# A change to a kernel

A Trainium2 kernel in raw Bass. Each change is traced through the code before it is run; then its result is given, and at the end why.

## The inputs

The reference program's inputs, by name, type and shape:

~~~text
L0_attn_x: float32 [8, 512, 256]
L0_attn_Wq: float32 [256, 256]
L0_attn_bq: float32 [256]
L0_attn_Wk: float32 [256, 256]
L0_attn_bk: float32 [256]
L0_attn_Wv: float32 [256, 256]
L0_attn_bv: float32 [256]
L0_attn_Wo: float32 [256, 256]
L0_attn_bo: float32 [256]
L0_ffn_w_gate: int32 [768, 256]
L0_ffn_w_up: int32 [768, 256]
L0_ffn_w_down: int32 [256, 768]
L1_attn_Wq: float32 [1024, 256]
L1_attn_Wk: float32 [1024, 256]
L1_attn_Wv: float32 [1024, 256]
L1_attn_Wo: float32 [256, 1024]
L1_ffn_W_r: float32 [256, 256]
L1_ffn_W_k: float32 [256, 256]
L1_ffn_W_v: float32 [256, 256]
L1_ffn_mu_r: float32 [256]
L1_ffn_mu_k: float32 [256]
~~~

## The kernel

This version passes the check below. Parts that the changes do not touch are left out, as marked.

~~~python
import numpy as np
import concourse.bass as bass
from concourse import mybir
from contextlib import ExitStack
F32 = mybir.dt.float32
F32R = mybir.dt.float32r
I32 = mybir.dt.int32
BF16 = mybir.dt.bfloat16
ALU = mybir.AluOpType
ACT = mybir.ActivationFunctionType
BATCH, T, D = 8, 512, 256
P = 128
NT = T // P
NC = D // P
EPS = 1e-5
BANK = 512
H0, HD0 = 16, 16
ROW0 = 64
KMAX = 3 * HD0
HID = 768
NM = HID // P
# ... lines 22 to 24 left out
NP1 = H1 // 2
# ... lines 26 to 29 left out
MASKED = -1.0e30
class Signal:
    def __init__(self, sem, per, before=0):
        self.sem, self.per, self.before = sem, per, before
# ... lines 34 to 42 stand in the diff
        return self.free.at(i, n - len(self.banks) + 1)
    def arrived(self, i, n):
        return self.full.at(i, n + 1)
def unit_cols(e, kt):
# ... lines 47 to 53 left out
def split_terms(hi, lo, whi, wlo):
# ... lines 55 to 64 left out
def program(nc, a):
    x_mid = nc.dram_tensor("x_mid", (BATCH, T, D), F32, kind="Internal").ap()
    tok = lambda ap, i: ap[i].rearrange("(t p) d -> p t d", p=P)
    with ExitStack() as ctx:
        psum = ctx.enter_context(nc.psum_tensor("psum", [P, 8, BANK], F32))
        banks = [psum[:, b, :] for b in range(8)]
        ident = ctx.enter_context(nc.sbuf_tensor("ident", [P, P], F32))
        expo = ctx.enter_context(nc.sbuf_tensor("expo", [P, NT], F32))
        for phase in (phase1, phase2):
            with ExitStack() as inner:
                phase(nc, inner, a, x_mid, tok, banks, ident, expo)
def load_split(nc, sp, act, dve, plan, staging, sems):
# ... lines 77 to 79 left out
        for n, (src, hi, lo, integer) in enumerate(plan):
# ... lines 81 to 84 left out
    for eng in (act, dve):
        if eng is None:
            continue
        for n, (src, hi, lo, integer) in enumerate(plan):
# ... lines 89 to 96 left out
class Norm:
    def __init__(self, nc, sb, sig, expo, name, count):
        self.nc, self.expo = nc, expo
        self.stats = sb(name + "_stats", [P, NT, 6])
        self.mv = sb(name + "_mv", [P, NT, 2])
        self.veps = sb(name + "_veps", [P, NT])
        self.rstd = sb(name + "_rstd", [P, NT])
        self.holder = sb(name + "_holder", [P, 1])
        self.stats_ready = sig(name + "_stats_ready", count * NT)
        self.mv_ready = sig(name + "_mv_ready", count * NT)
        self.var_ready = sig(name + "_var_ready", count)
        self.rstd_ready = sig(name + "_rstd_ready", count)
# ... lines 109 to 119 left out
    def gpsimd(self, pool, i, n):
        pool.wait_ge(self.var_ready.sem, self.var_ready.at(i, n + 1))
        self.nc.gpsimd.tensor_tensor(self.rstd[:], self.veps[:], self.expo[:],
                                     ALU.pow).then_inc(self.rstd_ready.sem, 1)
# ... lines 124 to 126 left out
def product(nc, out, terms, chunks):
    todo = [(l, r, c) for c in range(chunks) for l, r in terms]
    for k, (l, r, c) in enumerate(todo):
        last = nc.tensor.matmul(out, l(c), r(c), start=(k == 0), stop=(k == len(todo) - 1))
# ... lines 131 to 137 left out
def phase1(nc, ctx, a, x_mid, tok, banks, ident, expo):
    def sb(name, shape, dt=F32):
        return ctx.enter_context(nc.sbuf_tensor("l0_" + name, shape, dt))
    def sem(name):
        return ctx.enter_context(nc.semaphore("l0_" + name))
    def sig(name, per):
        return Signal(sem(name), per)
# ... lines 145 to 147 left out
    wd = [sb("wd" + s, [P, NM, D], F32R) for s in ("_hi", "_lo")]
    b_qkv = sb("b_qkv", [P, 3 * D])
    b_o = sb("b_o", [P, D])
    cos = sb("cos", [P, NT, HD0])
# ... lines 152 to 160 stand in the diff
    rowmax = sb("rowmax", [P, NT, H0])
    maxT = sb("maxT", [4, 2, T], F32R)
    outT = sb("outT", [P, T])
    rden = sb("rden", [P, NT, 4])
# ... lines 165 to 171 left out
    dve_holder = sb("dve_holder", [P, len(banks)])
    act_holder = sb("act_holder", [P, len(banks)])
    norm_x = Norm(nc, sb, sig, expo, "x", 1)
    norm_f = Norm(nc, sb, sig, expo, "f", 3)
    with nc.sbuf_tensor("l0_staging", [P, 2 * NM, T], F32) as raw:
# ... lines 177 to 180 left out
    with nc.sbuf_tensor("l0_probs", [P, PSLOTS, UNITS, BANK], F32) as probs:
        pass
    qkb = sb("qkb", [P, 2, 2 * D])
    rot = sb("rot", [P, 2, 2 * D])
# ... lines 185 to 197 stand in the diff
            if step < 4:
# ... lines 199 to 223 stand in the diff
        if name in ("x_T", "pv", "outT"):
            d_names.append((name, *k))
        elif name == "qkv":
            d_names += [("qk", *k), ("v", *k)]
        elif name == "max":
            d_names += [("max", *k, t) for t in range(NT)]
        elif name == "stack":
            s_names += [("stack", *k, which, half) for which in ("q", "k") for half in range(2)]
        elif name == "maxT":
            s_names.append(("maxT", *k))
        elif name == "score":
            s_names += [("score", *k, u) for u in range(UNITS)]
        elif name in ("att_T", "x1_T", "o", "down"):
            e_names.append((name, *k))
# ... lines 238 to 244 stand in the diff
    res_loaded = sig("res_loaded", 16)
    x_stored = sig("x_stored", 16)
    xn_ready = sig("xn_ready", NT)
    xT_hi = sig("xT_hi", NT)
# ... lines 249 to 256 left out
    stack_ready = sig("stack_ready", 2 * NT)
# ... lines 258 to 262 left out
    hid_hi = sig("hid_hi", NM)
    hid_split = sig("hid_split", NM)
    w_loaded = [sem(f"w_loaded{n}") for n in range(slots)]
    w_hi, w_lo = sem("w_hi"), sem("w_lo")
# ... lines 267 to 272 stand in the diff
    for c in range(NC):
        plan.append((a["wo"][c * P:(c + 1) * P, :], wo[0][:, c, :], wo[1][:, c, :], False))
    for c in range(NC):
        for g in range(2):
# ... lines 277 to 282 left out
    def _(sp):
        sp.dma_start(xin[:], tok(a["x"], 0)).then_inc(x_loaded.sem, 16)
        load_split(nc, sp, None, None, plan, staging, w_sems)
        def maxima(i):
            for g in range(4):
                sp.wait_ge(ring_s.free.sem, ring_s.free.at(i, su["maxT", g] + 1))
                for j in range(4):
                    row = ROW0 * (j % 2) + KMAX
# ... lines 291 to 297 stand in the diff
            sp.dma_start(tok(x_mid, i), x1[:]).then_inc(x_stored.sem, 16)
        def residual(i, first=False):
            if not first:
                sp.wait_ge(x_stored.sem, x_stored.at(i, 0))
            sp.dma_start(x1[:], tok(a["x"], i)).then_inc(res_loaded.sem, 16)
        next_x(0)
        maxima(0)
        residual(0, first=True)
        with sp.Fori(1, BATCH - 1) as i:
# ... lines 307 to 310 left out
        maxima(BATCH - 1)
        store(BATCH - 2)
        residual(BATCH - 1)
        store(BATCH - 1)
        sp.wait_ge(x_stored.sem, x_stored.at(BATCH, 0))
    @block.gpsimd
    def _(pool):
        nc.gpsimd.memset(ident[:], 0.0).then_inc(consts, 1)
        nc.gpsimd.memset(causal[:], 0.0).then_inc(consts, 1)
# ... lines 320 to 327 stand in the diff
                                    pattern=[[-1, P]], channel_multiplier=1).then_inc(consts, 1)
# ... lines 329 to 335 stand in the diff
            if t >= 2:
                pool.wait_ge(rop_ready.sem, rop_ready.at(i, t - 1))
            x = qkb[:, t % 2, :].rearrange("p (h e r) -> p h e r", e=2, r=HD0 // 2)
            r = rot[:, t % 2, :].rearrange("p (h e r) -> p h e r", e=2, r=HD0 // 2)
            for e in range(2):
                s = sin[:, t, 8 * e:8 * e + 8].unsqueeze(1).broadcast_to([P, 2 * H0, 8])
                nc.gpsimd.tensor_tensor(r[:, :, e, :], x[:, :, 1 - e, :], s, ALU.mult).then_inc(rot_ready.sem, 1)
        def rope(i, t):
            pool.wait_ge(stack_hi.sem, stack_hi.at(i, 2 * t + 2))
# ... lines 345 to 364 stand in the diff
        act.dma_start(b_o[:], a["b_o"].partition_broadcast(P)).then_inc(c_loaded, 16)
        act.dma_start(cos[:], a["cos"].rearrange("(t p) r -> p t r", p=P)).then_inc(c_loaded, 16)
# ... lines 367 to 377 stand in the diff
        def rope(i, t):
            act.wait_ge(rop_ready.sem, rop_ready.at(i, t + 1))
            if t:
                act.wait_ge(ring_s.full.sem, ring_s.arrived(i, su["stack", t - 1, "k", 1]))
# ... lines 382 to 388 stand in the diff
            for k, dst in (("q", qT), ("k", kT)):
                for half in range(2):
                    n = su["stack", t, k, half]
                    act.wait_ge(ring_s.full.sem, ring_s.arrived(i, n))
                    nc.scalar.activation(dst[:, 4 * half:4 * half + 4, t * P:(t + 1) * P],
                                         ring_s.bank(n).rearrange("p (a b) -> p a b", b=P),
                                         ACT.Copy).then_inc(ring_s.free.sem, 1)
        def row_max(i, g):
            n = su["maxT", g]
            act.wait_ge(ring_s.full.sem, ring_s.arrived(i, n))
            nc.scalar.activation(maxT[:, g % 2, :], ring_s.bank(n)[0:4, :], ACT.Copy,
                                 scale=-1.0).then_inc(ring_s.free.sem, 1)
        def score(i, p):
            if p >= PSLOTS:
                act.wait_ge(ring_d.full.sem, ring_d.arrived(i, du["pv", (p - PSLOTS) // 2]))
            for u in range(UNITS):
                n = su["score", p, u]
                act.wait_ge(ring_s.full.sem, ring_s.arrived(i, n))
                nc.scalar.activation(probs[:, p % PSLOTS, u, :], ring_s.bank(n), ACT.Exp,
                                     scale=HD0 ** -0.5).then_inc(ring_s.free.sem, 1)
        def y_T(name):
            def high(i, c):
                n = eu[name, c]
                act.wait_ge(ring_e.full.sem, ring_e.arrived(i, n))
                nc.scalar.activation(yT[0][:, c, :], ring_e.bank(n), ACT.Copy).then_inc(yT_hi.sem, 1)
            return high
        def hidden_high(i, m):
            act.wait_ge(ring_e.free.sem, ring_e.free.at(i, eu["up", m] + 1))
            nc.scalar.activation(hT[0][:, m, :], hid[:, m % 2, :], ACT.Copy).then_inc(hid_hi.sem, 1)
        def gate_up(i, m):
            n = eu["gate", m]
            act.wait_ge(ring_e.full.sem, ring_e.arrived(i, n))
            if m >= 2:
# ... lines 422 to 430 stand in the diff
        dve.wait_ge(c_loaded, 64)
        dve.wait_ge(consts, 11)
        for b in range(len(ring_d.banks)):
            nc.vector.memset(dve_holder[:, b:b + 1], 0.0).then_inc(ring_d.free.sem, 1)
        for b in range(len(ring_d.banks), len(ring_d.banks) + len(ring_e.banks)):
            nc.vector.memset(dve_holder[:, b:b + 1], 0.0).then_inc(ring_e.free.sem, 1)
        def x_stats(i):
            dve.wait_ge(x_loaded.sem, x_loaded.at(i, 16))
            norm_x.statistics(dve, i, 0, lambda t: xin[:, t, :], EPS)
        def x_norm(i):
            dve.wait_ge(norm_x.rstd_ready.sem, norm_x.rstd_ready.at(i, 1))
            for t in range(NT):
                norm_x.apply(xin[:, t, :], xin[:, t, :], t).then_inc(xn_ready.sem, 1)
        def x_T(i, t):
# ... lines 445 to 447 left out
            nc.vector.tensor_tensor(xT[1][:, :, cols], ring_d.bank(n)[:, 0:NC * P].rearrange("p (c q) -> p c q", c=NC),
                                    xT[0][:, :, cols].bitcast(F32), ALU.subtract).then_inc(ring_d.free.sem, 1)
        def qkv(i, t):
            n = du["qk", t]
            dve.wait_ge(ring_d.full.sem, ring_d.arrived(i, n))
# ... lines 453 to 456 left out
            dve.wait_ge(ring_d.full.sem, ring_d.arrived(i, n))
            nc.vector.tensor_tensor(
                v0[:, t, :, 0:HD0], ring_d.bank(n)[:, 0:D].rearrange("p (h r) -> p h r", r=HD0),
                b_qkv[:, 2 * D:3 * D].rearrange("p (h r) -> p h r", r=HD0), ALU.add).then_inc(ring_d.free.sem, 1)
            if t >= 2:
                dve.wait_ge(stack_ready.sem, stack_ready.at(i, 2 * (t - 1)))
            dve.wait_ge(ring_d.free.sem, ring_d.free.at(i, du["qk", t] + 1))
# ... lines 464 to 467 left out
        def rope(i, t):
            dve.wait_ge(rot_ready.sem, rot_ready.at(i, 2 * t + 2))
            dve.wait_ge(rope_cos.sem, rope_cos.at(i, t + 1))
            nc.vector.tensor_tensor(rop[:, t % 2, :], rop[:, t % 2, :], rot[:, t % 2, :], ALU.add).then_inc(rop_ready.sem, 1)
        def row_max(i, h):
# ... lines 473 to 477 left out
        def pv(i, g):
            n = du["pv", g]
            dve.wait_ge(ring_d.full.sem, ring_d.arrived(i, n))
            nc.vector.tensor_copy(outT[:], ring_d.bank(n)).then_inc(ring_d.free.sem, 1)
        def out_T(i, g):
            n = du["outT", g]
            dve.wait_ge(ring_d.full.sem, ring_d.arrived(i, n))
            view = ring_d.bank(n).rearrange("p (t j r) -> p t j r", t=NT, r=32)
            nc.vector.reciprocal(rden[:].unsqueeze(3), view[:, :, :, HD0:HD0 + 1]).then_inc(rden_ready.sem, 1)
# ... lines 487 to 490 left out
        def y_T(name):
            def low(i, c):
                n = eu[name, c]
                dve.wait_ge(yT_hi.sem, yT_hi.at(i, (0 if name == "att_T" else NC) + c + 1))
                nc.vector.tensor_tensor(yT[1][:, c, :], ring_e.bank(n), yT[0][:, c, :].bitcast(F32),
                                        ALU.subtract).then_inc(ring_e.free.sem, 1)
            return low
        def o(i, b):
            n = eu["o", b]
            dve.wait_ge(ring_e.full.sem, ring_e.arrived(i, n))
            nc.vector.tensor_tensor(xn[:, 2 * b:2 * b + 2, :], ring_e.bank(n).rearrange("p (t d) -> p t d", d=D),
                                    b_o[:].unsqueeze(1).broadcast_to([P, 2, D]), ALU.add).then_inc(ring_e.free.sem, 1)
        def o_stats(i):
            dve.wait_ge(ring_e.free.sem, ring_e.free.at(i, eu["o", 1] + 1))
            norm_f.statistics(dve, i, 0, lambda t: xn[:, t, :], EPS)
        def o_norm(i):
            dve.wait_ge(norm_f.rstd_ready.sem, norm_f.rstd_ready.at(i, 1))
            for t in range(NT):
                norm_f.apply(xn[:, t, :], xn[:, t, :], t).then_inc(normed.sem, 1)
# ... lines 510 to 512 left out
        def x1_stats(i):
            dve.wait_ge(x1_ready.sem, x1_ready.at(i, 1))
            norm_f.statistics(dve, i, 1, lambda t: x1[:, t, :], EPS)
        def x1_norm(i):
# ... lines 517 to 523 stand in the diff
                                           op0=ALU.add, op1=ALU.mult).then_inc(ring_e.free.sem, 1)
            n = eu["up", m]
            dve.wait_ge(ring_e.full.sem, ring_e.arrived(i, n))
            if m >= 2:
                dve.wait_ge(hid_split.sem, hid_split.at(i, m - 1))
            dve.wait_ge(ring_e.free.sem, ring_e.free.at(i, eu["gate", m] + 1))
            nc.vector.tensor_tensor(hid[:, m % 2, :], ring_e.bank(n), gated[:, m % 2, :], ALU.mult).then_inc(ring_e.free.sem, 1)
        unit = 2.0 / WSCALE ** 3
        half = lambda t: ring_e.bank(eu["down", t // 2])[:, (t % 2) * D:(t % 2 + 1) * D]
        def x2_stats(i):
            dve.wait_ge(ring_e.full.sem, ring_e.arrived(i, eu["down", 1]))
            norm_f.statistics(dve, i, 2, half, EPS * unit * unit)
        def x2_norm(i):
            dve.wait_ge(norm_f.rstd_ready.sem, norm_f.rstd_ready.at(i, 3))
            for t in range(NT):
                norm_f.apply(xn[:, t, :], half(t), t).then_inc((normed, ring_e.free)[t % 2].sem, 1)
            dve.wait_ge(normed.sem, normed.at(i, NT + NT // 2))
            dve.wait_ge(ring_e.free.sem, ring_e.free.at(i, eu["down", 1] + 1))
            nc.vector.tensor_tensor(x1[:], x1[:], xn[:], ALU.add).then_inc(x2_ready.sem, 1)
# ... lines 543 to 562 stand in the diff
                last.then_inc(ring_d.full.sem, 1)
        def stack(i, t):
            pe.wait_ge(stack_ready.sem, stack_ready.at(i, 2 * t + 2))
            for k, st in (("q", stackq), ("k", stackk)):
                for half in range(2):
                    n = su["stack", t, k, half]
# ... lines 569 to 575 stand in the diff
                pe.wait_ge(ring_s.free.sem, ring_s.free.at(i, su["stack", NT - 1, "k", 1] + 1))
            rows = slice(ROW0 * (h % 2), ROW0 * (h % 2) + KMAX)
            for t in range(NT):
                n = du["max", h, t]
                pe.wait_ge(ring_d.free.sem, ring_d.claim(i, n))
# ... lines 581 to 584 left out
        def max_T(i, g):
            n = su["maxT", g]
            pe.wait_ge(ring_s.free.sem, ring_s.claim(i, n))
            pe.wait_ge(ring_d.free.sem, ring_d.free.at(i, du["max", 4 * g + 3, NT - 1] + 1))
            for t in range(NT):
                last = nc.tensor.transpose(ring_s.bank(n)[0:4, t * P:(t + 1) * P], rowmax[:, t, 4 * g:4 * g + 4], ident[:])
            last.then_inc(ring_s.full.sem, 1)
        def score(i, p):
            pe.wait_ge(max_placed.sem, max_placed.at(i, 64 * (p // 2 + 1)))
            for u in range(UNITS):
                n = su["score", p, u]
                pe.wait_ge(ring_s.free.sem, ring_s.claim(i, n))
                rows = slice(ROW0 * (p % 2), ROW0 * (p % 2) + KMAX + 1)
                for e in range(2):
                    at = 2 * (p // 2) + e
                    for kt in range(NT):
                        unit, c0, c1 = unit_cols(e, kt)
                        if unit == u:
                            last = nc.tensor.matmul(ring_s.bank(n)[:, c0:c1], kT[rows, at, kt * P:(kt + 1) * P],
                                                    qT[rows, at, kt * P:T], start=True, stop=True)
                last.then_inc(ring_s.full.sem, 1)
        def pv(i, g):
            n = du["pv", g]
            pe.wait_ge(ring_d.free.sem, ring_d.claim(i, n))
            pe.wait_ge(masked.sem, masked.at(i, 3 * (2 * g + 2)))
            for kt in range(NT):
                for j in range(4):
                    h = 4 * g + j
                    u, c0, c1 = unit_cols(j // 2, kt)
                    last = nc.tensor.matmul(ring_d.bank(n)[32 * j:32 * j + 32, kt * P:T], v0[:, kt, h, :],
# ... lines 615 to 617 left out
        def out_T(i, g):
# ... lines 619 to 621 left out
            for t in range(NT):
                last = nc.tensor.transpose(ring_d.bank(n)[:, t * P:(t + 1) * P], outT[:, t * P:(t + 1) * P], ident[:])
            last.then_inc(ring_d.full.sem, 1)
        def y_T(name, src):
            def transposes(i, c):
                n = eu[name, c]
                pe.wait_ge(ring_e.free.sem, ring_e.claim(i, n))
                if name == "att_T":
                    pe.wait_ge(ring_d.free.sem, ring_d.free.at(i, du["outT", 3] + 1))
                else:
                    pe.wait_ge(yn_ready.sem, yn_ready.at(i, NT))
                for t in range(NT):
                    last = nc.tensor.transpose(ring_e.bank(n)[:, t * P:(t + 1) * P], src[:, t, c * P:(c + 1) * P], ident[:])
                last.then_inc(ring_e.full.sem, 1)
            return transposes
        def o(i, b):
            n = eu["o", b]
            pe.wait_ge(ring_e.free.sem, ring_e.claim(i, n))
            pe.wait_ge(ring_e.free.sem, ring_e.free.at(i, eu["att_T", NC - 1] + 1))
            for t in (2 * b, 2 * b + 1):
                last = token_major(nc, ring_e.bank(n)[:, (t % 2) * D:(t % 2 + 1) * D], yT, wo, t, slice(0, D), NC)
            last.then_inc(ring_e.full.sem, 1)
        def gate_up(i, m):
            pe.wait_ge(ring_e.free.sem, ring_e.free.at(i, eu["x1_T", NC - 1] + 1))
            for k, name in enumerate(("gate", "up")):
                n = eu[name, m]
                pe.wait_ge(ring_e.free.sem, ring_e.claim(i, n))
                cols = slice(k * HID + m * P, k * HID + (m + 1) * P)
                width_major(nc, ring_e.bank(n), yT, wgu, cols, NC).then_inc(ring_e.full.sem, 1)
        def down(i, b):
# ... lines 652 to 654 left out
            for t in (2 * b, 2 * b + 1):
                last = token_major(nc, ring_e.bank(n)[:, (t % 2) * D:(t % 2 + 1) * D], hT, wd, t, slice(0, D), NM)
# ... lines 657 to 660 left out
def phase2(nc, ctx, a, x_mid, tok, banks, ident, expo):
    def sb(name, shape, dt=F32):
        return ctx.enter_context(nc.sbuf_tensor("l1_" + name, shape, dt))
    def sem(name):
        return ctx.enter_context(nc.semaphore("l1_" + name))
    def sig(name, per):
        return Signal(sem(name), per)
# ... lines 668 to 687 left out
    mix = sb("mix", [P, 2, NC, T])
# ... lines 689 to 694 left out
    pool_holder = sb("pool_holder", [P, NP1])
    dve_holder = sb("dve_holder", [P, len(banks)])
    act_holder = sb("act_holder", [P, len(banks)])
    norm_x = Norm(nc, sb, sig, expo, "x", 1)
    norm_f = Norm(nc, sb, sig, expo, "f", 3)
    flat = probs[:].rearrange("p a b c -> p (a b c)")
    staging = [flat[:, s * F1:(s + 1) * F1] for s in range(2 * UNITS * BANK // F1)]
# ... lines 702 to 712 stand in the diff
        order += [("q", step)] if step < NP1 else []
        order += scores[0:2]
        order += [("k", step)] if step < NP1 else []
        order += scores[2:4]
        order += [("o", step - 4)] if step >= 4 else []
        order += scores[4:5]
        order += values[0:1]
# ... lines 720 to 743 stand in the diff
    ring_o = Ring(banks[6:8], sig("o_full", len(ou)), sig("o_free", len(ou)))
    x_loaded = sig("x_loaded", 16)
    res_loaded = sig("res_loaded", 16)
    x_stored = sig("x_stored", 16)
# ... lines 748 to 752 left out
    proj_hi = sig("proj_hi", 4 * NP1)
    lo_split = sig("lo_split", 2 * NP1)
    k_twice = sig("k_twice", 4 * NP1)
# ... lines 756 to 772 left out
    consts = sem("consts")
# ... lines 774 to 777 left out
    for c in range(NP1):
        plan.append((a["wo1"][c * P:(c + 1) * P, :], wo[0][:, c, :], wo[1][:, c, :], False))
    block = ctx.enter_context(nc.Block())
    @block.sync
    def _(sp):
# ... lines 783 to 789 stand in the diff
            sp.dma_start(tok(a["out"], i), x3[:]).then_inc(x_stored.sem, 16)
        def residual(i, first=False):
            if not first:
                sp.wait_ge(x_stored.sem, x_stored.at(i, 0))
            sp.dma_start(x3[:], tok(x_mid, i)).then_inc(res_loaded.sem, 16)
        next_x(0)
        residual(0, first=True)
        with sp.Fori(1, BATCH - 1) as i:
# ... lines 798 to 800 left out
        store(BATCH - 2)
        residual(BATCH - 1)
        store(BATCH - 1)
        sp.wait_ge(x_stored.sem, x_stored.at(BATCH, 0))
    @block.gpsimd
    def _(pool):
        nc.gpsimd.memset(v1[:, :, :, HD1:HD1 + 1], 1.0).then_inc(consts, 1)
        nc.gpsimd.memset(xs[:, :, 0:1], 0.0).then_inc(consts, 1)
        def score(i, p, u):
# ... lines 810 to 813 left out
        def mixed(i, c):
            for k, dst in enumerate((mixr, mixk)):
                pool.wait_ge(mix_hi.sem, mix_hi.at(i, 2 * c + k + 1))
                nc.gpsimd.tensor_tensor(dst[1][:, c, :], mix[:, k, c, :], dst[0][:, c, :].bitcast(F32),
                                        ALU.subtract).then_inc(mix_split.sem, 1)
        def key(i, c):
            pool.wait_ge(kact_hi.sem, kact_hi.at(i, c + 1))
            nc.gpsimd.tensor_tensor(kact[1][:, c, :], relu[:, c, :], kact[0][:, c, :].bitcast(F32),
                                    ALU.subtract).then_inc(kact_split.sem, 1)
        program(pool, {
            "x_stats": lambda i: norm_x.gpsimd(pool, i, 0), "score": score,
            "o_stats": lambda i: norm_f.gpsimd(pool, i, 0), "x3_stats": lambda i: norm_f.gpsimd(pool, i, 1),
            "mix": mixed, "key": key, "x4_stats": lambda i: norm_f.gpsimd(pool, i, 2)})
    @block.scalar
    def _(act):
        act.dma_start(mu[:], a["mu"]).then_inc(c_loaded, 16)
        load_split(nc, None, act, None, plan, staging, w_sems)
        for b in range(len(ring_s.banks)):
# ... lines 832 to 838 stand in the diff
        def projected(name, dst):
            def high(i, p):
                n = du[name, p]
                act.wait_ge(ring_d.full.sem, ring_d.arrived(i, n))
                for e in range(2):
                    half = slice(64 * e, 64 * e + 64)
                    nc.scalar.activation(dst[half, p % 2, e, :], ring_d.bank(n)[half, :], ACT.Copy).then_inc(proj_hi.sem, 1)
            return high
        def score(i, p, u):
            if u == 0 and p >= 2:
                act.wait_ge(ring_d.full.sem, ring_d.arrived(i, du["pv", p - 2, 1]))
            n = su["score", p, u]
            act.wait_ge(ring_s.full.sem, ring_s.arrived(i, n))
            nc.scalar.activation(probs[:, p % 2, u, :], ring_s.bank(n), ACT.Tanh,
                                 scale=HD1 ** -0.5 / CLAMP).then_inc(ring_s.free.sem, 1)
            if u >= UNITS - 2:
                part = probs[:, p % 2, 0:3, :] if u == UNITS - 2 else probs[:, p % 2, 3:5, :]
                act.wait_ge(ring_s.free.sem, ring_s.free.at(i, su["score", p, 2 if u == UNITS - 2 else u] + 1))
                nc.scalar.activation(part, part, ACT.Exp, scale=CLAMP).then_inc(exped.sem, 1)
        def att_T(i, p):
            n = tu["att_T", p]
            act.wait_ge(ring_t.full.sem, ring_t.arrived(i, n))
            nc.scalar.activation(attT[0][:, p % 2, :], ring_t.bank(n), ACT.Copy).then_inc(attT_hi.sem, 1)
        def mixed(i, c):
            for k, dst in enumerate((mixr, mixk)):
                act.wait_ge(mix_ready.sem, mix_ready.at(i, 2 * c + k + 1))
                nc.scalar.activation(dst[0][:, c, :], mix[:, k, c, :], ACT.Copy).then_inc(mix_hi.sem, 1)
# ... lines 866 to 869 left out
        def key(i, c):
            act.wait_ge(sq_ready.sem, sq_ready.at(i, c + 1))
            nc.scalar.activation(kact[0][:, c, :], relu[:, c, :], ACT.Copy).then_inc(kact_hi.sem, 1)
# ... lines 873 to 875 left out
    def _(dve):
# ... lines 877 to 881 left out
        def x_stats(i):
            dve.wait_ge(x_loaded.sem, x_loaded.at(i, 16))
            norm_x.statistics(dve, i, 0, lambda t: xin[:, t, :], EPS)
        def x_norm(i):
# ... lines 886 to 888 left out
        def x_T(i, t):
# ... lines 890 to 928 left out
        def att_T(i, p):
# ... lines 930 to 934 left out
        def o_stats(i):
            dve.wait_ge(ring_o.full.sem, ring_o.arrived(i, 1))
            norm_f.statistics(dve, i, 0, o_half, EPS)
        def o_norm(i):
# ... lines 939 to 945 left out
        def x3_stats(i):
            dve.wait_ge(x3_ready.sem, x3_ready.at(i, 1))
            norm_f.statistics(dve, i, 1, lambda t: x3[:, t, :], EPS)
        def x3_norm(i):
# ... lines 950 to 952 left out
        def x3_T(i, c):
# ... lines 954 to 957 left out
            dve.wait_ge(ring_f.free.sem, ring_f.free.at(i, fu["x3_T", c] + 1))
# ... lines 959 to 963 left out
        def receptance(i, b):
            n = fu["r", b]
            dve.wait_ge(ring_f.full.sem, ring_f.arrived(i, n))
            nc.vector.tensor_copy(sig_r[:, 2 * b:2 * b + 2, :].rearrange("p t d -> p (t d)"),
                                  ring_f.bank(n)).then_inc(ring_f.free.sem, 1)
        def key(i, c):
            n = fu["key", c]
            dve.wait_ge(ring_f.full.sem, ring_f.arrived(i, n))
# ... lines 972 to 974 left out
        def out(i, b):
            n = fu["out", b]
            dve.wait_ge(gate_ready.sem, gate_ready.at(i, b + 1))
            dve.wait_ge(ring_f.full.sem, ring_f.arrived(i, n))
# ... lines 979 to 981 left out
        def x4_stats(i):
            dve.wait_ge(ring_f.free.sem, ring_f.free.at(i, fu["out", 1] + 1))
            norm_f.statistics(dve, i, 2, lambda t: xn[:, t, :], 4 * EPS)
        def x4_norm(i):
            dve.wait_ge(norm_f.rstd_ready.sem, norm_f.rstd_ready.at(i, 3))
            for t in range(NT):
                norm_f.apply(xn[:, t, :], xn[:, t, :], t).then_inc(normed.sem, 1)
            dve.wait_ge(normed.sem, normed.at(i, NT // 2 + NT))
            nc.vector.tensor_tensor(x3[:], x3[:], xn[:], ALU.add).then_inc(x4_ready.sem, 1)
        program(dve, {"x_stats": x_stats, "x_norm": x_norm, "x_T": x_T, "v": v, "q": q, "k": k, "pv": pv, "att_T": att_T,
                      "o_stats": o_stats, "o_norm": o_norm, "x3_stats": x3_stats, "x3_norm": x3_norm, "x3_T": x3_T,
                      "mix": mixed, "r": receptance, "key": key, "out": out, "x4_stats": x4_stats, "x4_norm": x4_norm})
    @block.tensor
    def _(pe):
        pe.wait_ge(consts, 2)
# ... lines 997 to 1010 stand in the diff
                n = du[name, p]
                pe.wait_ge(ring_d.free.sem, ring_d.claim(i, n))
                width_major(nc, ring_d.bank(n), xT, w, slice(p * P, (p + 1) * P), NC).then_inc(ring_d.full.sem, 1)
            return products
        def score(i, p, u):
            slot, n = p % 2, su["score", p, u]
            if u == 0:
                pe.wait_ge(k_twice.sem, k_twice.at(i, 4 * p + 4))
            pe.wait_ge(ring_s.free.sem, ring_s.claim(i, n))
            for e in range(2):
                for kt in range(NT):
                    unit, c0, c1 = unit_cols(e, kt)
                    if unit == u:
# ... lines 1024 to 1026 left out
                        last = nc.tensor.matmul(bank, kl[:, slot, e, kt * P:(kt + 1) * P], qs[:, slot, e, kt * P:T],
                                                start=False, stop=True)
            last.then_inc(ring_s.full.sem, 1)
        def pv(i, p, e):
            n = du["pv", p, e]
            pe.wait_ge(masked.sem, masked.at(i, 3 * p + 3))
            pe.wait_ge(ring_d.free.sem, ring_d.claim(i, n))
            for qt in range(NT):
                cols = slice(qt * (HD1 + 1), (qt + 1) * (HD1 + 1))
                for kt in range(qt + 1):
                    u, c0, c1 = unit_cols(e, kt)
                    at = c0 + (qt - kt) * P
                    last = nc.tensor.matmul(ring_d.bank(n)[:, cols], probs[:, p % 2, u, at:at + P], v1[:, kt, 2 * p + e, :],
                                            start=(kt == 0), stop=(kt == qt))
            last.then_inc(ring_d.full.sem, 1)
        def att_T(i, p):
            n = tu["att_T", p]
            pe.wait_ge(ring_t.free.sem, ring_t.claim(i, n))
            pe.wait_ge(ring_d.free.sem, ring_d.free.at(i, du["pv", p, 1] + 1))
            for t in range(NT):
                last = nc.tensor.transpose(ring_t.bank(n)[:, t * P:(t + 1) * P], att[:, p % 2, t, :], ident[:])
            last.then_inc(ring_t.full.sem, 1)
        def o(i, p):
            if p == 0:
                pe.wait_ge(ring_o.free.sem, ring_o.claim(i, 1))
            pe.wait_ge(ring_t.free.sem, ring_t.free.at(i, tu["att_T", p] + 1))
            for t in range(NT):
                terms = split_terms(*attT, *wo)
                for k, (l, r) in enumerate(terms):
                    ends = p == NP1 - 1 and t % 2 == 1 and k == len(terms) - 1
                    last = nc.tensor.matmul(ring_o.bank(t // 2)[:, (t % 2) * D:(t % 2 + 1) * D],
# ... lines 1058 to 1061 left out
        def x3_T(i, c):
# ... lines 1063 to 1065 left out
            for t in range(NT):
                last = nc.tensor.transpose(ring_f.bank(n)[:, t * P:(t + 1) * P], xn[:, t, c * P:(c + 1) * P], ident[:])
            last.then_inc(ring_f.full.sem, 1)
        def tokens(name, x, cols, ready, count):
            def products(i, b):
# ... lines 1071 to 1073 left out
                for t in (2 * b, 2 * b + 1):
                    last = token_major(nc, ring_f.bank(n)[:, (t % 2) * D:(t % 2 + 1) * D], x, wrkv, t, cols, NC)
                last.then_inc(ring_f.full.sem, 1)
            return products
        def key(i, c):
# ... lines 1079 to 1109 left out
~~~

## The check

Each version is built for the chip and then run in the instruction-level simulator with its race detector on. The run must end, and the outputs must be finite and agree with the reference within bounds. A version can fail by a data race, a semaphore race, a deadlock, NaN or inf, wrong values, a read of memory that it has not written, or a refusal by the build. The simulator fills memory that was never written with NaN and refuses most reads of bytes that still belong to an earlier tile.

## Change 1, to the kernel above

~~~diff
--- before.py
+++ after.py
@@ -34,9 +34,9 @@
     def at(self, i, n):
         return i * self.per + n + self.before
 class Ring:
-    def __init__(self, banks, full, free):
+    def __init__(self, banks, full, free, before=0):
         self.banks, self.full, self.free = banks, full, free
-        free.before = len(banks)
+        full.before, free.before = before, before + len(banks)
     def bank(self, n):
         return self.banks[n % len(self.banks)]
     def claim(self, i, n):
@@ -152,9 +152,10 @@
     sin = sb("sin", [P, NT, HD0])
     causal = sb("causal", [P, P], BF16)
     identb = sb("identb", [P, P], BF16)
+    identr = sb("identr", [P, P], F32R)
     xin = sb("xin", [P, NT, D])
-    stackq = sb("stackq", [P, H0 * ROW0])
-    stackk = sb("stackk", [P, H0 * ROW0])
+    stackq = sb("stackq", [P, H0 * ROW0], F32R)
+    stackk = sb("stackk", [P, H0 * ROW0], F32R)
     qT = sb("qT", [P, PAIRS, T], F32R)
     kT = sb("kT", [P, PAIRS, T], F32R)
     v0 = sb("v0", [P, NT, H0, 32])
@@ -185,13 +186,14 @@
     rop = sb("rop", [P, 2, 2 * D])
     xT = [sb("xT" + s, [P, NC, T], F32R) for s in ("_hi", "_lo")]
     sb("probs_rest", [P, PSLOTS * UNITS * BANK - 12 * D - 2 * NC * T])
-    front = [("x_stats",), ("att_T", 0), ("att_T", 1), ("x_norm",), ("o", 0), ("o", 1),
-             ("x_T", 0), ("x_T", 1), ("x_T", 2), ("x_T", 3), ("o_stats",), ("qkv", 0), ("o_norm",),
-             ("x1_stats",), ("qkv", 1), ("rope", 0), ("x1_norm",), ("stack", 0), ("x1_T", 0), ("x1_T", 1),
-             ("rope", 1), ("qkv", 2), ("gate_up", 0), ("stack", 1), ("rope", 2), ("qkv", 3), ("gate_up", 1),
-             ("stack", 2), ("rope", 3), ("gate_up", 2), ("stack", 3)]
-    fill = {(0, 0): [("gate_up", 3)], (0, 2): [("gate_up", 4)], (1, 0): [("gate_up", 5)],
-            (2, 0): [("down", 0)], (2, 1): [("down", 1)], (3, 0): [("x2_stats",)], (3, 1): [("x2_norm",)]}
+    front = [("qkv", 0), ("att_T", 0), ("att_T", 1), ("qkv", 1), ("rope", 0), ("o", 0), ("o", 1), ("qkv", 2),
+             ("rope", 1), ("stack", 0), ("o_stats",), ("qkv", 3), ("rope", 2), ("o_norm",), ("stack", 1),
+             ("x1_stats",), ("rope", 3), ("stack", 2), ("x1_norm",), ("x1_T", 0), ("x1_T", 1), ("stack", 3)]
+    fill = {(0, 0): [("gate_up", 0)], (0, 1): [("hidden", 0)], (0, 2): [("gate_up", 1)], (0, 3): [("hidden", 1)],
+            (1, 0): [("gate_up", 2)], (1, 1): [("hidden", 2)], (1, 2): [("gate_up", 3)], (1, 3): [("hidden", 3)],
+            (2, 0): [("gate_up", 4)], (2, 1): [("hidden", 4)], (3, 0): [("gate_up", 5)], (3, 1): [("hidden", 5)],
+            (4, 0): [("x_stats",), ("down", 0)], (4, 2): [("x_norm",)],
+            (5, 1): [("down", 1)], (5, 2): [("x2_stats",)]}
     heads = []
     for step in range(6):
         for j in range(4):
@@ -199,25 +201,28 @@
                 heads.append(("max", 4 * step + j))
             if j == 0 and 1 <= step < 5:
                 heads.append(("maxT", step - 1))
-            heads += fill.get((step, j), [])
             if j == 1 and step >= 2:
                 heads.append(("pv", step - 2))
+            heads += fill.get((step, j), [])
             if j == 3 and step >= 2:
                 heads.append(("outT", step - 2))
             if j >= 2 and 1 <= step < 5:
                 heads.append(("score", 2 * (step - 1) + j - 2))
-    order = front + heads
-    ffn = {"att_T", "o", "o_stats", "o_norm", "x1_stats", "x1_norm", "x1_T", "gate_up", "down", "x2_stats", "x2_norm"}
-    attention = {name for name, *_ in order} - ffn
+    order = front + heads + [("x_T", t) for t in range(NT)] + [("x2_norm",)]
+    ffn = {"att_T", "o", "o_stats", "o_norm", "x1_stats", "x1_norm", "x1_T", "gate_up", "hidden", "down", "x2_stats", "x2_norm"}
+    first = {"x_stats", "x_norm", "x_T"}
+    attention = {name for name, *_ in order} - ffn - first
     def run(pieces, stages):
         for name, *k in order:
             for names, i in stages:
                 if name in names and name in pieces:
                     pieces[name](i, *k)
     def program(eng, pieces):
-        run(pieces, [(attention, 0)])
-        with eng.Fori(1, BATCH) as i:
-            run(pieces, [(attention, i), (ffn, i - 1)])
+        run(pieces, [(first, 0)])
+        run(pieces, [(first, 1), (attention, 0)])
+        with eng.Fori(1, BATCH - 1) as i:
+            run(pieces, [(first, i + 1), (attention, i), (ffn, i - 1)])
+        run(pieces, [(attention, BATCH - 1), (ffn, BATCH - 2)])
         run(pieces, [(ffn, BATCH - 1)])
     d_names, s_names, e_names = [], [], []
     for name, *k in order:
@@ -238,7 +243,7 @@
         elif name == "gate_up":
             e_names += [("gate", *k), ("up", *k)]
     du, su, eu = uses(d_names), uses(s_names), uses(e_names)
-    ring_d = Ring(banks[0:3], sig("d_full", len(du)), sig("d_free", len(du)))
+    ring_d = Ring(banks[0:3], sig("d_full", len(du)), sig("d_free", len(du)), before=NT)
     ring_s = Ring(banks[3:6], sig("s_full", len(su)), sig("s_free", len(su)))
     ring_e = Ring(banks[6:8], sig("e_full", len(eu)), sig("e_free", len(eu)))
     x_loaded = sig("x_loaded", 16)
@@ -267,6 +272,7 @@
     w_sems = (w_loaded, w_hi, w_lo)
     c_loaded = sem("c_loaded")
     consts = sem("consts")
+    identr_ready = sem("identr_ready")
     plan = []
     for c in range(NC):
         plan.append((a["wqkv"][c * P:(c + 1) * P, :], wqkv[0][:, c, :], wqkv[1][:, c, :], False))
@@ -291,7 +297,7 @@
                     sp.dma_start(qT[row:row + 1, 2 * g + j // 2, :].bitcast(F32),
                                  maxT[j:j + 1, g % 2, :].bitcast(F32)).then_inc(max_placed.sem, 16)
         def next_x(i):
-            sp.wait_ge(ring_d.full.sem, ring_d.arrived(i, du["x_T", NT - 1]))
+            sp.wait_ge(ring_d.full.sem, ring_d.arrived(i - 1, du["x_T", NT - 1]))
             sp.dma_start(xin[:], tok(a["x"], i + 1)).then_inc(x_loaded.sem, 16)
         def store(i):
             sp.wait_ge(x2_ready.sem, x2_ready.at(i, 1))
@@ -320,8 +326,8 @@
         nc.gpsimd.memset(identb[:], 0.0).then_inc(consts, 1)
         nc.gpsimd.memset(expo[:], -0.5).then_inc(consts, 1)
         nc.gpsimd.memset(v0[:], 1.0).then_inc(consts, 1)
-        nc.gpsimd.memset(stackq[:], 0.0).then_inc(consts, 1)
-        nc.gpsimd.memset(stackk[:], 0.0).then_inc(consts, 1)
+        nc.gpsimd.memset(stackq[:].bitcast(F32), 0.0).then_inc(consts, 1)
+        nc.gpsimd.memset(stackk[:].bitcast(F32), 0.0).then_inc(consts, 1)
         pool.wait_ge(consts, 7)
         for eye in (ident, identb):
             nc.gpsimd.affine_select(out=eye[:], in_=eye[:], compare_op=ALU.not_equal, fill=1.0, base=0,
@@ -329,7 +335,7 @@
         nc.gpsimd.affine_select(out=causal[:], in_=causal[:], compare_op=ALU.is_ge, fill=MASKED, base=0,
                                 pattern=[[-1, P]], channel_multiplier=1).then_inc(consts, 1)
         ones = stackk[:].rearrange("p (h r) -> p h r", r=ROW0)[:, :, KMAX:KMAX + 1]
-        nc.gpsimd.memset(ones, 1.0).then_inc(consts, 1)
+        nc.gpsimd.memset(ones.bitcast(F32), 1.0).then_inc(consts, 1)
         pool.wait_ge(c_loaded, 64)
         def qkv(i, t):
             pool.wait_ge(ring_d.free.sem, ring_d.free.at(i, du["qk", t] + 1))
@@ -345,20 +351,20 @@
             for k, (stack, lo) in enumerate(((stackq, 1), (stackk, 2))):
                 st = stack[:].rearrange("p (h r) -> p h r", r=ROW0)
                 full = rop[:, t % 2, k * D:(k + 1) * D].rearrange("p (h r) -> p h r", r=HD0)
-                nc.gpsimd.tensor_tensor(st[:, :, lo * HD0:(lo + 1) * HD0].bitcast(F32R), full,
-                                        st[:, :, 0:HD0], ALU.subtract).then_inc(stack_ready.sem, 1)
+                nc.gpsimd.tensor_tensor(st[:, :, lo * HD0:(lo + 1) * HD0], full,
+                                        st[:, :, 0:HD0].bitcast(F32), ALU.subtract).then_inc(stack_ready.sem, 1)
         def score(i, p):
             pool.wait_ge(ring_s.free.sem, ring_s.free.at(i, su["score", p, UNITS - 1] + 1))
             hold(nc, pool_holder[:, p:p + 1], expo)
             mask_pair(pool, nc, probs[:, p % PSLOTS, :, :], masked)
-        def gate_up(i, m):
+        def hidden(i, m):
             pool.wait_ge(hid_hi.sem, hid_hi.at(i, m + 1))
             nc.gpsimd.tensor_tensor(hT[1][:, m, :], hid[:, m % 2, :], hT[0][:, m, :].bitcast(F32),
                                     ALU.subtract).then_inc(hid_split.sem, 1)
         program(pool, {
             "x_stats": lambda i: norm_x.gpsimd(pool, i, 0), "qkv": qkv, "rope": rope, "score": score,
             "o_stats": lambda i: norm_f.gpsimd(pool, i, 0), "x1_stats": lambda i: norm_f.gpsimd(pool, i, 1),
-            "gate_up": gate_up, "x2_stats": lambda i: norm_f.gpsimd(pool, i, 2)})
+            "hidden": hidden, "x2_stats": lambda i: norm_f.gpsimd(pool, i, 2)})
     @block.scalar
     def _(act):
         act.dma_start(b_qkv[:], a["b_qkv"].partition_broadcast(P)).then_inc(c_loaded, 16)
@@ -367,11 +373,12 @@
         act.dma_start(sin[:], a["sin"].rearrange("(t p) r -> p t r", p=P)).then_inc(c_loaded, 16)
         load_split(nc, None, act, None, plan, staging, w_sems)
         act.wait_ge(consts, 11)
+        nc.scalar.activation(identr[:], ident[:], ACT.Copy).then_inc(identr_ready, 1)
         for b in range(len(ring_s.banks)):
             nc.scalar.activation(act_holder[:, b:b + 1], expo[:, 0:1], ACT.Copy).then_inc(ring_s.free.sem, 1)
         def x_T(i, t):
             n = du["x_T", t]
-            act.wait_ge(ring_d.full.sem, ring_d.arrived(i, n))
+            act.wait_ge(ring_d.full.sem, ring_d.arrived(i - 1, n))
             nc.scalar.activation(xT[0][:, :, t * P:(t + 1) * P],
                                  ring_d.bank(n)[:, 0:NC * P].rearrange("p (c q) -> p c q", c=NC),
                                  ACT.Copy).then_inc(xT_hi.sem, 1)
@@ -382,7 +389,7 @@
             for k, (stack, step) in enumerate(((stackq, 2), (stackk, 1))):
                 st = stack[:].rearrange("p (h s r) -> p h s r", s=ROW0 // HD0, r=HD0)
                 full = rop[:, t % 2, k * D:(k + 1) * D].rearrange("p (h r) -> p h r", r=HD0)
-                nc.scalar.activation(st[:, :, 0:step + 1:step, :].bitcast(F32R),
+                nc.scalar.activation(st[:, :, 0:step + 1:step, :],
                                      full.unsqueeze(2).broadcast_to([P, H0, 2, HD0]),
                                      ACT.Copy).then_inc(stack_hi.sem, 1)
         def stack(i, t):
@@ -422,9 +429,8 @@
                 act.wait_ge(ring_e.free.sem, ring_e.free.at(i, eu["up", m - 2] + 1))
             nc.scalar.activation(gated[:, m % 2, :], ring_e.bank(n), ACT.Tanh,
                                  scale=0.5 * WSCALE).then_inc(th_ready.sem, 1)
-            hidden_high(i, m)
         program(act, {"x_T": x_T, "rope": rope, "stack": stack, "maxT": row_max, "score": score,
-                      "att_T": y_T("att_T"), "x1_T": y_T("x1_T"), "gate_up": gate_up})
+                      "att_T": y_T("att_T"), "x1_T": y_T("x1_T"), "gate_up": gate_up, "hidden": hidden_high})
     @block.vector
     def _(dve):
         load_split(nc, None, None, dve, plan, staging, w_sems)
@@ -517,7 +523,7 @@
             dve.wait_ge(norm_f.rstd_ready.sem, norm_f.rstd_ready.at(i, 2))
             for t in range(NT):
                 norm_f.apply(xn[:, t, :], x1[:, t, :], t).then_inc(yn_ready.sem, 1)
-        def gate_up(i, m):
+        def hidden(i, m):
             n = eu["gate", m]
             dve.wait_ge(th_ready.sem, th_ready.at(i, m + 1))
             nc.vector.scalar_tensor_tensor(out=gated[:, m % 2, :], in0=gated[:, m % 2, :], scalar=1.0, in1=ring_e.bank(n),
@@ -543,20 +549,21 @@
         program(dve, {
             "x_stats": x_stats, "x_norm": x_norm, "x_T": x_T, "qkv": qkv, "rope": rope, "max": row_max, "pv": pv,
             "outT": out_T, "att_T": y_T("att_T"), "x1_T": y_T("x1_T"), "o": o, "o_stats": o_stats, "o_norm": o_norm,
-            "x1_stats": x1_stats, "x1_norm": x1_norm, "gate_up": gate_up, "x2_stats": x2_stats, "x2_norm": x2_norm})
+            "x1_stats": x1_stats, "x1_norm": x1_norm, "hidden": hidden, "x2_stats": x2_stats, "x2_norm": x2_norm})
     @block.tensor
     def _(pe):
         pe.wait_ge(consts, 11)
+        pe.wait_ge(identr_ready, 1)
         pe.wait_ge(w_lo, len(plan))
         def x_T(i, t):
             n = du["x_T", t]
-            pe.wait_ge(ring_d.free.sem, ring_d.claim(i, n))
+            pe.wait_ge(ring_d.free.sem, ring_d.claim(i - 1, n))
             pe.wait_ge(xn_ready.sem, xn_ready.at(i, t + 1))
             for c in range(NC):
                 last = nc.tensor.transpose(ring_d.bank(n)[:, c * P:(c + 1) * P], xin[:, t, c * P:(c + 1) * P], ident[:])
             last.then_inc(ring_d.full.sem, 1)
         def qkv(i, t):
-            pe.wait_ge(ring_d.free.sem, ring_d.free.at(i, du["x_T", t] + 1))
+            pe.wait_ge(ring_d.free.sem, ring_d.free.at(i - 1, du["x_T", t] + 1))
             for n, cols in ((du["qk", t], slice(0, 2 * D)), (du["v", t], slice(2 * D, 3 * D))):
                 pe.wait_ge(ring_d.free.sem, ring_d.claim(i, n))
                 last = token_major(nc, ring_d.bank(n)[:, 0:cols.stop - cols.start], xT, wqkv, t, cols, NC)
@@ -569,7 +576,8 @@
                     pe.wait_ge(ring_s.free.sem, ring_s.claim(i, n))
                     for b in range(4):
                         p = 4 * half + b
-                        last = nc.tensor.transpose(ring_s.bank(n)[:, b * P:(b + 1) * P], st[:, p * P:(p + 1) * P], ident[:])
+                        last = nc.tensor.matmul(ring_s.bank(n)[:, b * P:(b + 1) * P], st[:, p * P:(p + 1) * P], identr[:],
+                                                start=True, stop=True)
                     last.then_inc(ring_s.full.sem, 1)
         def row_max(i, h):
             if h == 0:
@@ -702,11 +710,11 @@
     staging += [mix[:, k, :, :].rearrange("p c t -> p (c t)") for k in range(2)]
     staging += [t[:].rearrange("p a b -> p (a b)") for t in (xn, dx)]
     slots = len(staging)
-    order = [("x_stats",), ("o_stats",), ("x_norm",), ("x_T", 0), ("x_T", 1), ("x_T", 2), ("x_T", 3), ("o_norm",)]
-    order += [("v", t, b) for t in range(NT) for b in range(2)]
-    fill = {0: [("x3_stats",)], 1: [("x3_norm",), ("x3_T", 0), ("x3_T", 1)], 2: [("mix", 0)], 3: [("mix", 1)],
-            5: [("r", 0)], 6: [("r", 1)], 7: [("key", 0)], 8: [("key", 1)], 9: [("out", 0)], 10: [("out", 1)],
-            11: [("x4_stats",), ("x4_norm",)]}
+    order = [("v", t, b) for t in range(NT) for b in range(2)]
+    order[4:4] = [("o_stats",)]
+    fill = {0: [("o_norm",)], 1: [("x3_stats",)], 2: [("x3_norm",), ("x3_T", 0), ("x3_T", 1)], 3: [("mix", 0)], 4: [("mix", 1)],
+            5: [("x_stats",)], 6: [("x_norm",)], 7: [("r", 0), ("r", 1)], 8: [("key", 0), ("key", 1)], 9: [("out", 0)],
+            10: [("out", 1)], 11: [("x4_stats",), ("x4_norm",)]}
     for step in range(NP1 + 4):
         scores = [("score", step - 1, u) for u in range(UNITS)] if 1 <= step <= NP1 else []
         values = [("pv", step - 2, e) for e in range(2)] if 2 <= step <= NP1 + 1 else []
@@ -720,24 +728,29 @@
         order += fill.get(step, [])
         order += values[1:2]
         order += [("att_T", step - 3)] if 3 <= step <= NP1 + 2 else []
+        if step == NP1 + 1:
+            order += [("x_T", t) for t in range(NT)]
     mixing = {"o_stats", "o_norm", "x3_stats", "x3_norm", "x3_T", "mix", "r", "key", "out", "x4_stats", "x4_norm"}
-    attention = {name for name, *_ in order} - mixing
+    first = {"x_stats", "x_norm", "x_T"}
+    attention = {name for name, *_ in order} - mixing - first
     def run(pieces, stages):
         for name, *k in order:
             for names, i in stages:
                 if name in names and name in pieces:
                     pieces[name](i, *k)
     def program(eng, pieces):
-        run(pieces, [(attention, 0)])
-        with eng.Fori(1, BATCH) as i:
-            run(pieces, [(attention, i), (mixing, i - 1)])
+        run(pieces, [(first, 0)])
+        run(pieces, [(first, 1), (attention, 0)])
+        with eng.Fori(1, BATCH - 1) as i:
+            run(pieces, [(first, i + 1), (attention, i), (mixing, i - 1)])
+        run(pieces, [(attention, BATCH - 1), (mixing, BATCH - 2)])
         run(pieces, [(mixing, BATCH - 1)])
     du = uses([u for u in order if u[0] in ("x_T", "v", "q", "k", "pv")])
     su = uses([u for u in order if u[0] == "score"])
     tu = uses([u for u in order if u[0] == "att_T"])
     fu = uses([u for u in order if u[0] in ("x3_T", "r", "key", "out")])
     ou = uses([("o", 0), ("o", 1)])
-    ring_d = Ring(banks[0:2], sig("d_full", len(du)), sig("d_free", len(du)))
+    ring_d = Ring(banks[0:2], sig("d_full", len(du)), sig("d_free", len(du)), before=NT)
     ring_s = Ring(banks[2:4], sig("s_full", len(su)), sig("s_free", len(su)))
     ring_t = Ring(banks[4:5], sig("t_full", len(tu)), sig("t_free", len(tu)))
     ring_f = Ring(banks[5:6], sig("f_full", len(fu)), sig("f_free", len(fu)))
@@ -783,7 +796,7 @@
         sp.dma_start(xin[:], tok(x_mid, 0)).then_inc(x_loaded.sem, 16)
         load_split(nc, sp, None, None, plan, staging, w_sems)
         def next_x(i):
-            sp.wait_ge(ring_d.full.sem, ring_d.arrived(i, du["x_T", NT - 1]))
+            sp.wait_ge(ring_d.full.sem, ring_d.arrived(i - 1, du["x_T", NT - 1]))
             sp.dma_start(xin[:], tok(x_mid, i + 1)).then_inc(x_loaded.sem, 16)
         def store(i):
             sp.wait_ge(x4_ready.sem, x4_ready.at(i, 1))
@@ -832,7 +845,7 @@
             nc.scalar.activation(act_holder[:, b:b + 1], expo[:, 0:1], ACT.Copy).then_inc(ring_s.free.sem, 1)
         def x_T(i, t):
             n = du["x_T", t]
-            act.wait_ge(ring_d.full.sem, ring_d.arrived(i, n))
+            act.wait_ge(ring_d.full.sem, ring_d.arrived(i - 1, n))
             nc.scalar.activation(xT[0][:, :, t * P:(t + 1) * P],
                                  ring_d.bank(n)[:, 0:NC * P].rearrange("p (c q) -> p c q", c=NC),
                                  ACT.Copy).then_inc(xT_hi.sem, 1)
@@ -997,14 +1010,17 @@
         pe.wait_ge(w_lo, len(plan))
         def x_T(i, t):
             n = du["x_T", t]
-            pe.wait_ge(ring_d.free.sem, ring_d.claim(i, n))
+            pe.wait_ge(ring_d.free.sem, ring_d.claim(i - 1, n))
             pe.wait_ge(xn_ready.sem, xn_ready.at(i, t + 1))
             for c in range(NC):
                 last = nc.tensor.transpose(ring_d.bank(n)[:, c * P:(c + 1) * P], xin[:, t, c * P:(c + 1) * P], ident[:])
             last.then_inc(ring_d.full.sem, 1)
         def v(i, t, b):
             n = du["v", t, b]
-            pe.wait_ge(ring_d.free.sem, ring_d.free.at(i, du["x_T", NT - 1] + 1) if n == NT else ring_d.claim(i, n))
+            if n == 0:
+                pe.wait_ge(ring_d.free.sem, ring_d.free.at(i - 1, du["x_T", NT - 1] + 1))
+            else:
+                pe.wait_ge(ring_d.free.sem, ring_d.claim(i, n))
             token_major(nc, ring_d.bank(n), xT, wv, t, slice(b * BANK, (b + 1) * BANK), NC).then_inc(ring_d.full.sem, 1)
         def projected(name, w):
             def products(i, p):
~~~

### Trace

1. The hunks, in the order of the diff:
   - `Ring` takes `before`: it shifts `full` and `free`.
   - Phase 1 adds `identr` ([P, P], F32R). `stackq` and `stackk` become F32R.
   - `front`, `fill` and `heads` are reordered. `gate_up` is divided into `gate_up` and `hidden`.
   - `x_T` moves to the end of `order` and runs one batch ahead. `program` gets a new prologue, loop range and epilogue.
   - Phase 1 `ring_d` (banks 0-2) gets `before=NT`. Semaphore `identr_ready` is new.
   - `next_x`, and `x_T` on ACT and PE, use `i - 1`. The wait in `qkv` on PE uses `i - 1`.
   - Pool memsets and the rope subtract change bitcasts. ACT rope drops its bitcast.
   - ACT writes `identr`. ACT, DVE and Pool dictionaries get `hidden`.
   - PE `stack` becomes a matmul against `identr`.
   - Phase 2 has the same shift for `order`, `program`, `ring_d` (banks 0-1), `next_x`, `x_T` and `v`.

2. `ring_d` counts, phase 1. The uses per batch are 8 (qk, v) + 64 (max) + 4 (pv) + 4 (outT) + 4 (x_T) = 84, and x_T holds 80 to 83. `full.before` is 4 and `free.before` is 7.
   - In the prologue, x_T(0, 0) claims `free.at(-1, 80 - 3 + 1)` = -84 + 78 + 7 = 1. DVE's memsets of `dve_holder` give 3, so it goes.
   - x_T(0, 3) claims 4, which is 3 plus the release of the first x_T. Banks run 80 % 3 = 2, then 0, 1, 2. Use 0 of batch 0 takes bank 0 and claims 5, that is, two x_T releases, the second of which was bank 0.
   - Since 84 % 3 = 0, the rotation holds in later batches. At i = 3, `arrived(2, 80)` = 168 + 81 + 4 = 253 = 4 + 3·84 - 3, the first x_T for batch 3. The counts close.

3. Phase 2 `ring_d`: `du` is 8 v plus q, k, pv per pair plus 4 x_T, or 12 + 4·NP1, even for any NP1, so two banks rotate. x_T is placed after the `values[1:2]` of step NP1 + 1, the last step with a pv, so it holds the last four indices. `v` with n = 0 waits for `free.at(i - 1, du["x_T", NT - 1] + 1)`, which for i = 0 is 4 + 2 = 6: two initial plus four releases. That closes.

4. Batches covered by `program`: first runs 0, 1, then i + 1 for i = 1..6, so 2..7. Attention runs 0, 1..6, 7. The ffn runs 0..5, 6, 7. Each runs once. `next_x(0)` waits `arrived(-1, 83)` = -84 + 84 + 4 = 4, the end of x_T(0), then loads x(1). Lines 307 to 310 are left out, so the SP loop body is not read further.

5. `xT` lies in the space of `probs`, which is released by `pass` before `qkb`, `rot`, `rop` and `xT` are made. Does x_T(i + 1) overwrite probabilities still in use? It stands after ("pv", 3) in `order`. PE runs MATMULs in program order as the Trainium skill's TensorE page states, and ACT writes `xT[0]` only after `ring_d.arrived(i - 1, n)`. The pv reads are finished by then.

6. `identr`: ACT copies it from `ident` after `act.wait_ge(consts, 11)`. The increments are 7 memsets, 2 eyes, 1 causal and 1 ones = 11. PE waits `identr_ready` for 1 before any stack. `st.T @ identity` is the transpose that was there, and 0, 1 and the rounded parts all pass through as they are. The memsets with `.bitcast(F32)` write the F32R buffers before the same count of 11. Operands are SBUF, output is PSUM: legal.

7. `hidden` against `gate_up`: gate m and up m take both banks 6 and 7. gate_up(1) at (0, 2) needs hidden(0) at (0, 1), which stands before it. The same holds to gate_up(5) at (3, 0) after hidden(4) at (2, 1). Then down(0) at (4, 0) follows hidden(5) at (3, 1). No cycle here.

8. The new `front` must respect every wait that points at an earlier piece. DVE qkv(2) waits `stack_ready.at(i, 2)`, given by Pool rope(0), which stands earlier. DVE qkv(3) needs rope(1), also earlier. The wait in ACT `rope` is different:
   `if t: act.wait_ge(ring_s.full.sem, ring_s.arrived(i, su["stack", t - 1, "k", 1]))`.
   So rope(1) needs stack(0) entirely done on PE. The old order had ("stack", 0) before ("rope", 1). The new one has `("rope", 1), ("stack", 0)`. Is this harmless because PE does not run rope?

9. Run it for batch 0. `s_names` gives four uses per stack: q0, q1, k0, k1, numbers 0 to 3. `ring_s` is `banks[3:6]`, three banks, and `free.before` is 3. ACT gives 3 initial increments from `act_holder`.
   - PE: after qkv(2) comes stack(0). `stack_ready` reaches 2 once ACT rope(0) and Pool rope(0) are done, which depends on nothing stalled. Claims are n = 0: 0 - 2 + 3 = 1; n = 1: 2; n = 2: 3; all met. For n = 3 the claim is `free.at(0, 1)` = 4. PE stops with full = 3.
   - ACT: after rope(0) its next attention piece is rope(1). It waits rop_ready 2, then `arrived(0, 3)` = `full.at(0, 4)` = 4. It stops at full = 3.
   - The fourth free increment comes from ACT's `stack` piece, `ACT.Copy).then_inc(ring_s.free.sem, 1)`, which is after rope(1) in ACT's own program.

10. Could another engine release a bank of `ring_s`? The printed increments of `ring_s.free` are all `nc.scalar.activation` in `stack`, `row_max` and `score`, plus the three initial ones. Pool and SP only wait on it. ScalarE's queue is strict FIFO, as the Trainium skill's PSUM page states, so ACT's copy cannot overtake the wait. PE waits for ACT and ACT waits for PE, on every schedule.

11. Does rope(1) get there at all? rop_ready 2 needs Pool `qkv(1)`, `rope_cos` and DVE rope(1). DVE qkv(1) has no t >= 2 wait. They complete. rope(2) before stack(1) and rope(3) before stack(2) have the same shape, but are never met.

12. The rest. Space grows by 512 bytes for `identr`; the total cannot be formed from the printed lines. Phase 2 is not reached. The data hazards looked at close in steps 5 to 7.

13. Forecast: the fault met first is the cycle of step 9 between ACT rope(1) and the fourth use of PE stack(0), certain in the straight-line prologue for batch 0. The lines left out could still matter, for example through a refusal by the build before that. The run should end as a deadlock.

Verdict before the run: it deadlocks (chance of passing: 3 in 100).

### Result

The version deadlocked.

~~~text
DeadlockException: Deadlock detected!
simulate(): machine quiescent with 21 timeline(s) still parked — deadlock:
  core 0 I-1430: parked on SemWait { wait: SyncWait { sync_type: semaphore, id: 108, ant_name: Some("l0_d_full"), wait_mode: sem_ge_imm, wait_value: Some(11), wait_reg: None }, receive_overhead_ns: 11 }
  core 0 I-225: parked on SemWait { wait: SyncWait { sync_type: semaphore, id: 126, ant_name: Some("l0_stack_hi"), wait_mode: sem_ge_imm, wait_value: Some(4), wait_reg: None }, receive_overhead_ns: 35 }
  core 0 I-2721: parked on SemWait { wait: SyncWait { sync_type: semaphore, id: 111, ant_name: Some("l0_s_free"), wait_mode: sem_ge_imm, wait_value: Some(4), wait_reg: None }, receive_overhead_ns: 29 }
  core 0 I-596: parked on SemWait { wait: SyncWait { sync_type: semaphore, id: 110, ant_name: Some("l0_s_full"), wait_mode: sem_ge_imm, wait_value: Some(4), wait_reg: None }, receive_overhead_ns: 8 }
[cut]
~~~

## Trying a fix

Step 9 found it. I-596 is ACT `rope(1)` at `l0_s_full` 4, I-2721 is PE `stack(0)` claiming `l0_s_free` 4; I-225 (`l0_stack_hi` 4) is Pool `rope(1)`, I-1430 (`l0_d_full` 11) is DVE `qkv(3)`. The rest is cut. Each `stack(t - 1)` must precede `rope(t)`; the wait protects single-buffered stacks.

~~~diff
--- before.py
+++ after.py
@@ -188,6 +188,6 @@
     sb("probs_rest", [P, PSLOTS * UNITS * BANK - 12 * D - 2 * NC * T])
     front = [("qkv", 0), ("att_T", 0), ("att_T", 1), ("qkv", 1), ("rope", 0), ("o", 0), ("o", 1), ("qkv", 2),
-             ("rope", 1), ("stack", 0), ("o_stats",), ("qkv", 3), ("rope", 2), ("o_norm",), ("stack", 1),
-             ("x1_stats",), ("rope", 3), ("stack", 2), ("x1_norm",), ("x1_T", 0), ("x1_T", 1), ("stack", 3)]
+             ("stack", 0), ("rope", 1), ("o_stats",), ("qkv", 3), ("stack", 1), ("o_norm",), ("rope", 2),
+             ("x1_stats",), ("stack", 2), ("rope", 3), ("x1_norm",), ("x1_T", 0), ("x1_T", 1), ("stack", 3)]
     fill = {(0, 0): [("gate_up", 0)], (0, 1): [("hidden", 0)], (0, 2): [("gate_up", 1)], (0, 3): [("hidden", 1)],
             (1, 0): [("gate_up", 2)], (1, 1): [("hidden", 2)], (1, 2): [("gate_up", 3)], (1, 3): [("hidden", 3)],
~~~

ACT now drains `stack(t - 1)` before `rope(t)` waits for its fourth bank, so PE can finish it. `rope(1)` still precedes `qkv(3)`, which needs `stack_ready` 4. Ring totals and space are unchanged. The main risk is a second fault in code never reached: the late `x_T` over the probabilities' space, or phase 2. Printed counts close there, but left-out lines remain. Chance of passing: 80 in 100.

The patched version passed the check.

The pass confirms that the swapped order ends the deadlock and uncovers no second fault; the patched version was not run on a chip. It is a cure that keeps ACT's wait. It gives up one early slot: DVE's `rope(2)` now follows `o_norm`, which this fault did not require. "Its fourth bank" should read fourth use: `banks[3:6]` has three.

## Why change 1 failed

The rule is in the code: ACT may wait for a use of `ring_s` only after its own copies have released the banks which that use claims. Before the change, `front` placed `("stack", 0)`, `("stack", 1)` and `("stack", 2)` ahead of `("rope", 1)`, `("rope", 2)` and `("rope", 3)`. The Trainium skill's hang page lists unsatisfiable waits as a cause, so a chip would hang too (not run).

The trace in hindsight. Steps 8 to 10 decided it, and they hold. Step 11 rested on left-out lines of `qkv` for the claim that `rop_ready` reaches 2; the message settles that, since ACT is parked on the later wait. The same cycle shape for `rope(2)` and `rope(3)`, named in step 11, is absent from the patched version, where `("stack", 1)` and `("stack", 2)` come first. The SP loop body in step 4 and the space total in step 12 stayed unread; the patched version passed with both unchanged. It also passed with phase 2 as the change left it, which the failing run had not reached.

To carry over. When pieces of a shared schedule are reordered, replay each engine's own sequence: a wait for another engine's later uses of a ring must not stand ahead of this engine's releases of that ring, when those uses outnumber the banks.
